# A change to a kernel

A Trainium2 kernel in raw Bass. Each change is traced through the code before it is run; then its result is given, and at the end why.

## The inputs

The reference program's inputs, by name, type and shape:

~~~text
L0_attn_hidden_states: float32 [16, 512, 256]
L0_attn_qkv_w: float32 [768, 256]
L0_attn_q_norm_w: float32 [256]
L0_attn_k_norm_w: float32 [256]
L0_attn_lr_proj_w: float32 [12, 256]
L0_attn_lr_proj_b: float32 [12]
L0_attn_w0: float32 [4, 128, 64]
L0_attn_w1: float32 [4, 64, 128]
L0_attn_w2: float32 [4, 128, 64]
L0_ffn_centroids: float32 [16, 256]
L0_ffn_expert_biases: float32 [16]
L0_ffn_Wr: float32 [16, 256, 256]
L0_ffn_br: float32 [16, 256]
L0_ffn_Ws: float32 [2, 256, 256]
L0_ffn_bs: float32 [2, 256]
L1_attn_gamma: float32 [256]
L1_attn_w_qkv: float32 [256, 3072]
L1_attn_w_out: float32 [1024, 256]
L1_ffn_weight: float32 [256, 256]
L1_ffn_alpha: float32 [1]
L1_ffn_bias: float32 [256]
~~~

## The kernel

This version passes the check below. Parts that the changes do not touch are left out, as marked.

~~~python
from contextlib import ExitStack
import concourse.bass as bass
from concourse import mybir
F32 = mybir.dt.float32
F32R = mybir.dt.float32r
ALU = mybir.AluOpType
ACT = mybir.ActivationFunctionType
AX = mybir.AxisListType
P = 128
D = 256
KD = D // P
NE = 16
NS = 2
FH, FD, FM = 4, 64, 128
H, DH = 16, 64
S = 512
TB = S // P
HP = H // 2
U = 2
GU = TB // U
TOP = 2
class Step:
    def __init__(self, reg, scale, const):
        self.reg, self.scale, self.const = reg, scale, const
# ... lines 25 to 31 left out
    def times(self, per, k=0):
        base = per * self.const + k
        return base if self.reg is None else self.reg * (self.scale * per) + base
def after(eng, sem, per, step, k):
    value = step.times(per, k)
# ... lines 37 to 47 left out
class Kept:
    def __init__(self, nc, ctx, tiles):
        def sb(name, shape, dt=F32):
            return ctx.enter_context(nc.sbuf_tensor(name, shape, dt))
# ... lines 52 to 54 left out
        self.alpha_bc = sb("alpha_bc", [P, 1])
class Sorted:
    def __init__(self, nc, ctx, tiles):
        def sb(name, shape, dt=F32):
            return ctx.enter_context(nc.sbuf_tensor(name, shape, dt))
# ... lines 60 to 64 left out
def need(eng, sem, per, n, k):
    if per * n + k > 0 and n >= 0:
        eng.wait_ge(sem, per * n + k)
def route(nc, io, rows, part, region, jobs, kept, order, raw, raw_in):
    x_dram = io["x"].rearrange("(g t p) d -> g p t d", t=TB, p=P)
    GN = x_dram.shape[0]
    NU = GN * GU
    XR, XN, XT = 3, 5, 7
    spare = rows.shape[0] - NE * region
    with ExitStack() as ctx:
        def sb(name, shape, dt=F32):
            return ctx.enter_context(nc.sbuf_tensor(f"{name}_a", shape, dt))
        def sem(name):
            return ctx.enter_context(nc.semaphore(f"{name}_a"))
        def bank(name, n=1):
            return ctx.enter_context(nc.psum_tensor(f"{name}_a", [P, n, 512], F32))
# ... lines 81 to 99 left out
        before = sb("before", [P, P], F32R)
# ... lines 101 to 103 left out
        power = sb("power", [P, 2, 12])
        eps = sb("eps", [P, 8])
# ... lines 106 to 113 left out
        stats = sb("stats", [P, 2, TB, 6])
        mv = sb("mv", [P, 2, TB, 2])
        rstd = sb("rstd", [P, 2, 3, TB])
# ... lines 117 to 127 left out
        acc = sb("acc", [P, 2, U, D])
# ... lines 129 to 145 left out
        psB = bank("psB")
        psC = bank("psC")
        small_in = [sem(f"small_in{i}") for i in range(8)]
        x_in = [sem(f"x_in{i}") for i in range(XR)]
        stored = [sem(f"stored{i}") for i in range(2)]
        sent = [sem(f"sent{i}") for i in range(XN)]
        (const_in, const_pool, const_dve, split_act, split_dve, tern_dve, tern_pe, ln_dve, ln_pool, ln_act, t_pe,
         t_act, t_dve, r_pe, r_act, r_dve, z_pool, zs_dve, zq_dve, q_pe, q_act, q_dve, g_pe, g_act, g_dve, g_pool, b_pe, b_act,
         rt_dve, rt_act, c_pe, tb_dve, tb_in, ends_in) = map(sem, (
# ... lines 155 to 168 left out
        def _(sp):
            def load_x(g):
                if g < GN:
# ... lines 172 to 186 left out
            sp.dma_start(kept.alpha_bc[:], io["alpha"].partition_broadcast(P)).then_inc(const_in, 16)
            sp.wait_ge(const_pool, POOL_CONST)
# ... lines 189 to 195 stand in the diff
                if v % 2 == 0 and v >= -4:
                    load_x((v + 4) // 2 + XR)
# ... lines 198 to 201 left out
                if v == NU:
# ... lines 203 to 206 left out
            for r in range(XN):
                sp.wait_ge(sent[r], 16 * TOP * TB * len(range(r, GN, XN)))
            for e in range(NE):
                at = sp.value_load(ends_u[0:1, e:e + 1], min_val=0, max_val=NE * region - P)
                sp.dma_start(rows[bass.ds(at, P), :], zeros[:]).then_inc(ends_in, 16)
            sp.wait_ge(ends_in, 16 * (NE + spare // P))
            sp.wait_ge(tb_in, 32)
            for r in range(2):
                sp.wait_ge(stored[r], 16 * (NU // 2))
        @block.gpsimd
        def _(g):
            own = [0]
            def const(ins):
                ins.then_inc(const_pool, 1)
# ... lines 221 to 247 left out
            def hidden_low(u, p):
                c = 2 * u + p
                need(g, g_act, 2, c, 2)
                g.tensor_tensor(hd[1][:, u % 2, p], th[:, c % 2], hd[0][:, u % 2, p].bitcast(F32),
                                ALU.subtract).then_inc(g_pool, 1)
            def scatter(v, which):
                q, first = (v - 1) // 2, TB * ((v - 1) % 2)
                if 0 <= q < GN:
                    need(g, rt_dve, ROUTE, q, ROUTE)
                    for i in which:
                        t, k = (first + i) // TOP, (first + i) % TOP
                        n = q * TB + t
                        g.indirect_dma_start(out=rows[:, :], out_offset=bass.IndirectOffsetOnAxis(
                            ap=kept.place[:, k, n:n + 1], axis=0), in_=xn[:, q % XN, t], in_offset=None).then_inc(sent[q % XN], 16)
            for v in steps:
                f2 = v + 2
                if 0 <= f2 < NU:
                    need(g, zs_dve, 1, f2, 1)
                    need(g, zq_dve, 3, f2 - 4, 1)
                    g.tensor_tensor(sums[:, f2 % 4, :, FH:FH + 1], sums[:, f2 % 4, :, FH:FH + 1], eps[:, 4:4 + U].unsqueeze(2),
                                    ALU.add).then_inc(z_pool, 1)
# ... lines 269 to 285 stand in the diff
        @block.scalar
        def _(a):
            a.wait_ge(small_in[IN_Q], 16)
            a.activation(wq[0][:], raw_q[:], ACT.Copy).then_inc(split_act, 1)
            def rest_of_weights():
                for w, source, i in ((w0, raw_0, IN_0), (w2, raw_2, IN_2)):
                    a.wait_ge(small_in[i], 16)
                    a.activation(w[0][:], source[:], ACT.Copy).then_inc(split_act, 1)
                a.wait_ge(small_in[IN_1], 16)
                a.activation(w1[0][:], raw_1[:], ACT.Copy, scale=0.5).then_inc(split_act, 1)
                a.wait_ge(tern_dve, 4)
                a.activation(wshare[0][:], mean_s[:], ACT.Copy).then_inc(split_act, 1)
                a.wait_ge(tern_dve, 6)
                a.wait_ge(const_pool, POOL_CONST)
                a.activation(bshare[0:1, :], mean_b[:], ACT.Copy).then_inc(split_act, 1)
            def hidden_tanh(u, p):
# ... lines 302 to 305 left out
                a.activation(th[:, c % 2], psG[:, :, 0:U * P], ACT.Tanh, scale=0.5).then_inc(g_act, 1)
            def hidden_high(u, p):
                c = 2 * u + p
                need(a, g_dve, 2, c, 2)
                need(a, b_pe, 1, u - 2, 1)
                a.activation(hd[0][:, u % 2, p], th[:, c % 2], ACT.Copy).then_inc(g_act, 1)
            for v in steps:
                f1, f3, f4 = v + 1, v + 3, v + 4
                if 0 <= v < NU:
                    hidden_tanh(v, 0)
                if 0 <= f4 < NU:
                    need(a, t_pe, 1, f4, 1)
                    need(a, b_pe, 1, f4 - XT, 1)
# ... lines 319 to 324 stand in the diff
                    need(a, r_act, 3, f3 - 2, 2)
                    for t in range(U):
                        a.activation(junk[:, f3 % 2, t], psR[:, t, 0:D], ACT.Square, scale=float(D) ** -0.5,
                                     accum_out=sums[:, f3 % 4, t, FH:FH + 1]).then_inc(r_act, 1)
                if 0 <= v < NU:
                    hidden_tanh(v, 1)
                if 0 <= f3 < NU:
# ... lines 332 to 334 left out
                if 0 <= f1 < NU:
                    need(a, q_pe, 1, f1, 1)
                    need(a, g_pe, 2, f1 - 2, 2)
# ... lines 338 to 351 stand in the diff
                        need(a, t_pe, 1, GU * (g - XN) + GU - 1, 1)
                    for t in range(TB):
                        a.activation(xn[:, g % XN, t], x[:, g % XR, t], ACT.Identity, bias=rstd[:, g % 2, 2, t:t + 1],
                                     scale=rstd[:, g % 2, 1, t:t + 1]).then_inc(ln_act, 1)
                q = (v + 2) // 2
                if v % 2 == 0 and 0 <= q < GN:
# ... lines 358 to 362 left out
        def _(v_):
            v = v_
            own = [0]
            def chain(ins):
                ins.then_inc(tern_dve, 1)
                own[0] += 1
                v.wait_ge(tern_dve, own[0])
            def rest_of_weights():
# ... lines 371 to 382 left out
                v.scalar_tensor_tensor(out=w1[1][:], in0=raw_1[:], scalar=0.5, in1=w1[0][:].bitcast(F32),
                                       op0=ALU.mult, op1=ALU.subtract).then_inc(split_dve, 1)
# ... lines 385 to 398 left out
            def hidden_product(u, p):
                c = 2 * u + p
                need(v, g_act, 2, c, 1)
                v.scalar_tensor_tensor(out=th[:, c % 2], in0=th[:, c % 2], scalar=1.0, in1=psG[:, :, 0:U * P],
                                       op0=ALU.add, op1=ALU.mult).then_inc(g_dve, 1)
                need(v, g_dve, 2, c, 1)
                v.tensor_tensor(th[:, c % 2], th[:, c % 2], psG[:, :, U * P:2 * U * P], ALU.mult).then_inc(g_dve, 1)
            def route_op(q, k, ins):
                ins.then_inc(rt_dve, 1)
# ... lines 408 to 447 left out
            def tables(ins):
                ins.then_inc(tb_dve, 1)
                last[0] += 1
                v.wait_ge(tb_dve, last[0])
            def make_tables():
# ... lines 453 to 463 left out
                v.tensor_reduce(jobs_f[:, 0], upto[:, 0], AX.X, ALU.add).then_inc(tb_dve, 1)
                v.tensor_tensor(upto[:, 1], upto[:, 0], in_tiles(tiles_f[:, 0], 2), ALU.mult).then_inc(tb_dve, 1)
# ... lines 466 to 471 left out
                v.scalar_tensor_tensor(out=jobs_u[:, 1], in0=jobs_f[:, 1], scalar=-float(P), in1=jobs_f[:, 2],
                                       op0=ALU.mult, op1=ALU.add).then_inc(tb_dve, 1)
            for s in steps:
# ... lines 475 to 481 left out
                if 0 <= f1 < NU:
                    need(v, z_pool, 2, f1, 2)
                    root = roots[:, f1 % 4]
                    v.scalar_tensor_tensor(out=qs[:, f1 % 4, 0], in0=root[:, :, FH:FH + 1].to_broadcast([P, U, FH]),
                                           scalar=1e-5, in1=root[:, :, 0:FH], op0=ALU.mult, op1=ALU.add).then_inc(zq_dve, 1)
                    need(v, zq_dve, 3, f1, 1)
                    v.reciprocal(qs[:, f1 % 4, 1], qs[:, f1 % 4, 0]).then_inc(zq_dve, 1)
                    need(v, zq_dve, 3, f1, 2)
                    need(v, q_pe, 1, f1 - 2, 1)
                    v.tensor_tensor(qn[:, f1 % 2].rearrange("p t (h d) -> p (t h) d", h=FH),
                                    qw[:, f1 % 3].rearrange("p t (h d) -> p (t h) d", h=FH),
                                    qs[:, f1 % 4, 1].rearrange("p t h -> p (t h)").unsqueeze(2).to_broadcast([P, U * FH, FD]),
                                    ALU.mult).then_inc(zq_dve, 1)
                if 0 <= f3 < NU:
# ... lines 496 to 498 left out
                    at = f3 % GU * U
                    v.tensor_tensor(qw[:, f3 % 3], psR[:, :, 0:D], in_tiles(qw_bc[:], U), ALU.mult).then_inc(r_dve, 1)
                    v.tensor_tensor(score[:, f3 // GU % 2, at:at + U], psR[:, :, D:D + NE], in_tiles(ebias_bc[:], U),
                                    ALU.add).then_inc(r_dve, 1)
                if s % 2 == 1 and 0 <= (s + 1) // 2 < GN:
                    choose((s + 1) // 2)
                if s % 2 == 0 and 0 <= s // 2 < GN:
# ... lines 506 to 511 stand in the diff
                                    ALU.add).then_inc(zs_dve, 1)
                if 0 <= f1 < NU:
                    need(v, q_act, 1, f1, 1)
                    v.tensor_tensor(qt[1][:, f1 % 2].rearrange("p a b c -> p (a b c)"), psQ[:, 0],
                                    qt[0][:, f1 % 2].rearrange("p a b c -> p (a b c)").bitcast(F32), ALU.subtract).then_inc(q_dve, 1)
                if s % 2 == 0 and 0 <= (s + 6) // 2 < GN:
                    g = (s + 6) // 2
                    v.wait_ge(x_in[g % XR], 16 * (g // XR + 1))
                    for t in range(TB):
                        v.bn_stats(stats[:, g % 2, t], x[:, g % XR, t]).then_inc(ln_dve, 1)
                    need(v, ln_dve, 9, g, 4)
                    need(v, ln_pool, 2, g - 2, 1)
                    for t in range(TB):
                        v.bn_aggr(mv[:, g % 2, t], stats[:, g % 2, t]).then_inc(ln_dve, 1)
                q = (s + 2) // 2
                if s % 2 == 0 and 0 <= q < GN:
# ... lines 528 to 538 stand in the diff
                                   (order.pick[:], masks[:, 0]), (rank_up[:], counts_i[:, 0:NE]),
                                   (ebase[:], counts_i[:, NE:2 * NE]), (jcol[:], counts_i[:, 2 * NE:2 * NE + 4])):
# ... lines 541 to 550 left out
                if s == NU - 1:
                    make_tables()
        @block.tensor
        def _(pe):
# ... lines 555 to 574 left out
            for v in steps:
# ... lines 576 to 578 left out
                if 0 <= f4 < NU:
                    g = f4 // GU
                    at = f4 % GU * U
# ... lines 582 to 601 left out
                if 0 <= f1 < NU:
                    need(pe, zq_dve, 3, f1, 3)
                    need(pe, q_dve, 1, f1 - 1, 1)
                    for p in range(FH // 2):
                        for t in range(U):
                            at = (p * U + t) * P
# ... lines 608 to 647 left out
def experts(nc, io, rows, results, region, jobs, early, kept, order, raw, raw_in):
    with ExitStack() as ctx:
        def sb(name, shape, dt=F32):
            return ctx.enter_context(nc.sbuf_tensor(f"{name}_e", shape, dt))
        def sem(name):
            return ctx.enter_context(nc.semaphore(f"{name}_e"))
        def bank(name, n=1):
            return ctx.enter_context(nc.psum_tensor(f"{name}_e", [P, n, 512], F32))
# ... lines 656 to 665 left out
        psY = bank("psY", 3)
# ... lines 667 to 736 left out
        def _(v):
# ... lines 738 to 744 left out
            for n in range(PAIRS + 1):
# ... lines 746 to 749 left out
                if m >= 0 and m % 2 == 1:
# ... lines 751 to 753 left out
                    v.tensor_copy(ys[:, m % 4].rearrange("p a b -> p (a b)"), psY[:, m % 3]).then_inc(y_dve, 1)
        @block.tensor
        def _(pe):
            def turn(n):
                if n < PAIRS:
# ... lines 759 to 762 left out
                    for t in range(U):
                        j = n * U + t
                        for k in range(KD):
                            at = (t * KD + k) * P
# ... lines 767 to 770 left out
            for n in range(PAIRS):
# ... lines 772 to 778 left out
                for t in range(U):
                    j = n * U + t
                    at = pe.value_load(order.table[0:1, j:j + 1], min_val=0, max_val=(NE - 1) * D)
# ... lines 782 to 790 left out
def phase_b(nc, io, xT_hi, xT_lo, base_dram, results, part_dram, early, kept):
    B = base_dram.shape[0]
    NH = B * H
# ... lines 794 to 797 left out
    with ExitStack() as ctx:
        def sb(name, shape, dt=F32):
            return ctx.enter_context(nc.sbuf_tensor(f"{name}_b", shape, dt))
        def sem(name):
            return ctx.enter_context(nc.semaphore(f"{name}_b"))
        inverse_dram = nc.dram_tensor("inverse_dram", [2, 2, S], F32, kind="Internal").ap()
        def bank(name, n=1):
            return ctx.enter_context(nc.psum_tensor(f"{name}_b", [P, n, 512], F32))
# ... lines 806 to 813 left out
        vals = [sb("vals_hi", [P, TB, H, DH + 1], F32R), sb("vals_lo", [P, TB, H, DH], F32R)]
# ... lines 815 to 820 left out
        acc = sb("acc", [P, TB, D])
# ... lines 822 to 825 left out
        fsum = sb("fsum", [P, 3, D])
        fx = sb("fx", [P, D])
        fy = sb("fy", [P, 2, TOP, D])
        fr = sb("fr", [P, D])
        ft = [sb(f"ft_{p}", [P, KD, P], F32R) for p in ("hi", "lo")]
# ... lines 831 to 837 stand in the diff
        psX = bank("psX")
        psY = bank("psY")
        w_in = [early.k_in] + [sem(f"w_in{i}") for i in range(1, 8)]
        (w_act, w_dve, ready, const_dve, kq_pe, kq_act, kq_dve, dup_k, dup_q, sn_pe, mx_dve, mt_pe, mr_dve,
         st_pe, exp_act, ph_act, ph_dve, pl_pool, pv_pe, nm_act, nm_dve, nm_pool, inv_out, inv_in, ot_act, ot_pool, v_pe, v_act, v_dve, o_pe, o_dve) = map(sem, (
             "w_act", "w_dve", "ready", "const_dve", "kq_pe", "kq_act", "kq_dve", "dup_k", "dup_q", "sn_pe",
             "mx_dve", "mt_pe", "mr_dve", "st_pe", "exp_act", "ph_act", "ph_dve", "pl_pool", "pv_pe", "nm_act", "nm_dve", "nm_pool", "inv_out", "inv_in", "ot_act",
             "ot_pool", "v_pe", "v_act", "v_dve", "o_pe", "o_dve"))
        spread_in = [sem(f"spread_in{j}") for j in range(2)]
        base_in = [sem(f"base_in{j}") for j in range(TB // U)]
        out_st = [sem(f"out_st{j}") for j in range(TB // U)]
# ... lines 849 to 857 stand in the diff
        wqkv_v = io["w_qkv"].rearrange("(k p) n -> p k n", p=P)
        for which, half in ((1, 0), (0, 0), (2, 0), (2, 1), (1, 1), (0, 1)):
            first = which * H * DH + half * S
# ... lines 861 to 867 left out
        STAGES = [flat(outs[:]), flat(pf[:, 0]), flat(pf[:, 1]), flat(inverse[:]), flat(acc[:])]
        def staged(c):
            return STAGES[c % len(STAGES)].rearrange("p (a b) -> p a b", a=chunks[c][0].shape[1])
        def value_slots(part, t, half):
# ... lines 872 to 893 stand in the diff
        def pair_at(g, d):
            return Step(g.reg, HP, (g.const + d) // 2)
        def unit(g):
            kind, d, number = UNITS[g.const % H]
            b = batch(g, d)
            if kind == "F" and number == 0 and b.const == B:
                return kind, b, number
            return (kind, b, number) if b.within(0, B) else None
        def former(g):
            for d in range(1, H):
                if unit(g + -d) is not None:
                    return unit(g + -d)
# ... lines 906 to 909 left out
        def q_unit(g):
            p = pair_at(g, 2)
# ... lines 912 to 918 stand in the diff
            def load_weights(c):
                sp.dma_start(staged(c), chunks[c][0]).then_inc(w_in[c], 16)
# ... lines 921 to 923 left out
            def load_base(b, j):
                after(sp, out_st[j], 16, b + -1, 16)
                sp.wait_ge(base_out[b.const % 2], 16 * TB * (b.const // 2 + 1))
                sp.dma_start(acc[:, U * j:U * j + U], base_dram[b.const, :, U * j:U * j + U, :]).then_inc(base_in[j], 16)
            def fetch(g):
                if g.const % H in LOADS:
                    n = ahead(g, LOADS[g.const % H])
                    if n is not None:
# ... lines 932 to 938 stand in the diff
                u = unit(g + -1)
                if u is None or u[0] != "F":
                    return
                n = TB * u[1].const + u[2]
                if n < NT:
                    at = slice(n % TB * P, (n % TB + 1) * P)
                    need(sp, f_act, 1, n, 1)
                    sp.dma_start(xT_hi[n // TB, :, :, at], ft[0][:].bitcast(F32)).then_inc(ft_out, 16)
                    need(sp, f_dve, 1, n, 1)
                    sp.dma_start(xT_lo[n // TB, :, :, at], ft[1][:].bitcast(F32)).then_inc(ft_out, 16)
                if n > 0:
                    m = n - 1
                    need(sp, fb_dve, 1, m, 1)
                    sp.dma_start(base_dram[m // TB, :, m % TB, :], fsum[:, m % 3]).then_inc(base_out[m // TB % 2], 16)
            def spread_sums(g):
                m = g + -1
                if m.within(0, NH):
# ... lines 956 to 962 left out
            def step(g):
# ... lines 964 to 975 left out
                if g.const % H == 12 and batch(g, 1).within(0, B):
                    after(sp, kq_pe, 2, pair_at(g, 2), 2)
                    sp.wait_ge(ft_out, 32 * TB * (batch(g, 1).const + 1))
# ... lines 979 to 1002 left out
                if b is not None:
                    after(sp, o_dve, OS, b, OS // 2 + j + 1)
                    sp.dma_start(out_dram[b.const, j], acc[:, U * j:U * j + U]).then_inc(out_st[j], 16)
                b, j = last_unit(g + -1)
                if b is not None and (b + 1).within(0, B):
                    load_base(b + 1, j)
                fetch(g)
            sp.dma_start(fbias_bc[:], io["fbias"].partition_broadcast(P)).then_inc(bias_in, 16)
# ... lines 1011 to 1014 left out
        def _(pool):
            identity = otf[:, 0:P]
# ... lines 1017 to 1025 stand in the diff
            def step(g):
                def low(c):
                    if c == 0:
# ... lines 1029 to 1031 left out
                    pool.tensor_tensor(pp[1][:, c], pf[:, c], pp[0][:, c].bitcast(F32), ALU.subtract).then_inc(pl_pool, 1)
                if g.const % H in GATHERS:
# ... lines 1034 to 1051 stand in the diff
                    pool.tensor_tensor(ot[1][:, p.slot(HP)], otf[:], ot[0][:, p.slot(HP)].bitcast(F32),
                                       ALU.subtract).then_inc(ot_pool, 1)
                if g.within(0, NH):
                    low(0)
                p = pair_at(g, -4)
                if g.const % 2 == 0 and p.within(0, NP):
                    after(pool, inv_in, 32, p, 32)
                    after(pool, nm_act, 4, p, 4)
                    after(pool, ot_pool, 1, p + -1, 1)
# ... lines 1061 to 1066 stand in the diff
            def split_high(c):
                src, (hi, lo), scaled = chunks[c]
# ... lines 1069 to 1071 left out
                if scaled:
                    for k in range(KD):
                        a.activation(hi[:, k], staged(c)[:, k], ACT.Copy, scale=gamma1[:, k:k + 1]).then_inc(w_act, 1)
                else:
                    a.activation(hi, staged(c), ACT.Copy).then_inc(w_act, KD)
            def step(g):
# ... lines 1078 to 1081 left out
                def high():
                    after(a, exp_act, 2, g, 1)
                    after(a, pv_pe, 2, g + -1, 1)
                    a.activation(pp[0][:, 0], pf[:, 0], ACT.Copy).then_inc(ph_act, 1)
                def values_high():
                    if unit(g) is not None and unit(g)[0] == "V":
                        kind, b, number = unit(g)
                        half, t = number // TB, number % TB
                        after(a, v_pe, 8, b, number + 1)
                        after(a, pv_pe, 2, Step(b.reg, H, (b.const - 1) * H + half * 8 + 7), 2)
                        if number == 0 and b.reg is None and b.const == 0:
                            a.wait_ge(ready, READY)
                        a.activation(value_slots(0, t, half), value_heads(psY[:, 0]), ACT.Copy).then_inc(v_act, 1)
                here, p = g.within(0, NH), q_unit(g)
                if g.reg is None and g.const == 0:
                    a.wait_ge(w_dve, KD * len(chunks))
                n = tile_at(g, 0)
# ... lines 1099 to 1106 stand in the diff
                        if n > 0:
                            a.wait_ge(ft_out, 32 * n)
                        a.activation(ft[0][:].rearrange("p a b -> p (a b)"), psY[:, 0, 0:D], ACT.Copy).then_inc(f_act, 1)
                def part(dst, j, scale):
                    a.activation(dst[0:DH, 2 * p.slot(2) + j], psX[j * DH:(j + 1) * DH, 0], ACT.Copy,
                                 scale=scale).then_inc(kq_act, 1)
                if p is not None:
# ... lines 1114 to 1116 left out
                    part(kA, 1, 1.0)
                if here:
# ... lines 1119 to 1124 stand in the diff
                    mine, other = slice(j * DH, (j + 1) * DH), slice((1 - j) * DH, (1 - j) * DH + 1)
                    values, total = slice(0, DH), slice(DH, DH + 1)
                    after(a, pv_pe, 2, m, 2)
                    after(a, nm_pool, 1, q + -2, 1)
                    a.activation(inverse[other, r], psV[total, m.slot(2)], ACT.Copy).then_inc(nm_act, 1)
                    a.activation(outs[mine, r], psV[values, m.slot(2)], ACT.Copy).then_inc(nm_act, 1)
                if p is not None:
# ... lines 1132 to 1135 left out
                if g.const % 2 == 0 and done.within(0, NP):
                    after(a, nm_pool, 1, done, 1)
                    if done.slot(HP) < HP // 2:
                        after(a, o_pe, OS, batch(g + -4, -1), OS // 2)
                    else:
# ... lines 1141 to 1147 stand in the diff
            for_steps(a, step)
        @block.vector
        def _(v):
            v.memset(kB[DH:DH + TB].bitcast(F32), 1.0).then_inc(const_dve, 1)
            v.wait_ge(gamma_in, 16 * KD)
            v.tensor_scalar(gamma1[:], gamma1[:], 1.0, None, ALU.add).then_inc(const_dve, 1)
            v.wait_ge(const_dve, 2)
            def split_low(c):
                src, (hi, lo), scaled = chunks[c]
                if scaled:
                    for k in range(KD):
                        v.wait_ge(w_act, KD * c + k + 1)
                        v.scalar_tensor_tensor(out=lo[:, k], in0=staged(c)[:, k], scalar=gamma1[:, k:k + 1],
                                               in1=hi[:, k].bitcast(F32), op0=ALU.mult,
# ... lines 1162 to 1165 left out
            def step(g):
                p = q_unit(g)
                def low(dst, hi, j, k, scale):
                    slot = 2 * p.slot(2) + j
                    after(v, kq_act, 4, p, k)
                    v.scalar_tensor_tensor(out=dst(slot), in0=psX[j * DH:(j + 1) * DH, 0], scalar=scale,
                                           in1=hi[0:DH, slot].bitcast(F32), op0=ALU.mult,
                                           op1=ALU.subtract).then_inc(kq_dve, 1)
                if p is not None:
# ... lines 1175 to 1181 left out
                if n.within(0, NH):
                    maximum(0)
                if n.within(0, NH):
                    maximum(1)
                if g.within(0, NH):
# ... lines 1187 to 1207 stand in the diff
                        after(v, mt_pe, 1, n, 1)
                        v.tensor_tensor(qB[DH:DH + TB, n.slot(4)].rearrange("r (t p) -> r t p", t=TB),
                                        psN[0:TB, 0, 0:P].unsqueeze(1).to_broadcast([TB, TB, P]),
                                        own_tile[:].unsqueeze(2).to_broadcast([TB, TB, P]), ALU.mult).then_inc(mr_dve, 1)
                def q_low(j):
                    if p is not None:
# ... lines 1214 to 1218 left out
                if unit(g) is not None:
                    kind, b, number = unit(g)
                    if kind == "V":
                        half, t = number // TB, number % TB
                        after(v, v_act, 8, b, number + 1)
                        v.tensor_tensor(value_slots(1, t, half), value_heads(psY[:, 0]),
                                        value_slots(0, t, half).bitcast(F32), ALU.subtract).then_inc(v_dve, 1)
                    elif kind == "O":
# ... lines 1227 to 1232 left out
                        here = acc[:, U * j:U * j + U]
                        v.tensor_tensor(here, psY[:, 0].rearrange("p (t n) -> p t n", t=U), here, ALU.add).then_inc(o_dve, 1)
                    else:
                        k = TB * b.const + number
                        if k < NT:
                            need(v, f_act, 1, k, 1)
                        else:
                            need(v, f_pe, 1, k, 1)
# ... lines 1241 to 1247 stand in the diff
                            if k > 0:
# ... lines 1249 to 1283 stand in the diff
            v.wait_ge(ready, READY)
            v.tensor_copy(ident[:], otf[:, 0:P]).then_inc(const_dve, 1)
            for_steps(v, step)
        @block.tensor
        def _(pe):
# ... lines 1289 to 1293 left out
            pe.wait_ge(ready, READY)
# ... lines 1295 to 1439 left out
def two_layers(nc, **io):
    N = io["x"].shape[0]
    B = N // S
# ... lines 1443 to 1450 left out
    base = nc.dram_tensor("base_dram", [B, P, TB, D], F32, kind="Internal").ap()
    with ExitStack() as ctx:
        early = Early(nc, ctx)
        kept = Kept(nc, ctx, N // P)
# ... lines 1455 to 1483 left out
def kernel(**inputs):
# ... lines 1485 to 1490 left out
    for name, value in lay_out(inputs).items():
        value = np.ascontiguousarray(value)
# ... lines 1493 to 1498 left out
~~~

## The check

Each version is built for the chip and then run in the instruction-level simulator with its race detector on. The run must end, and the outputs must be finite and agree with the reference within bounds. A version can fail by a data race, a semaphore race, a deadlock, NaN or inf, wrong values, a read of memory that it has not written, or a refusal by the build. The simulator fills memory that was never written with NaN and refuses most reads of bytes that still belong to an earlier tile.

## Change 1, to the kernel above

~~~diff
--- before.py
+++ after.py
@@ -189,7 +189,7 @@
             for i in range(spare // P):
                 sp.dma_start(rows[NE * region + i * P:NE * region + (i + 1) * P, :], zeros[:]).then_inc(ends_in, 16)
             for v in steps:
-                u = v - 1
+                u = v - 2
                 if 0 <= u < NU:
                     need(sp, b_act, 1, u, 1)
                     sp.dma_start(part[u], acc[:, u % 2]).then_inc(stored[u % 2], 16)
@@ -269,17 +269,17 @@
                     need(g, z_pool, 2, f2, 1)
                     g.tensor_tensor(roots[:, f2 % 4].rearrange("p a b -> p (a b)"), sums[:, f2 % 4].rearrange("p a b -> p (a b)"),
                                     power[:, 1, 0:U * (FH + 1)], ALU.pow).then_inc(z_pool, 1)
-                scatter(v, (0, 1))
-                if 0 <= v < NU:
-                    hidden_low(v, 0)
-                scatter(v, (2,))
-                if v % 2 == 0 and 0 <= (v + 6) // 2 < GN:
-                    a = (v + 6) // 2
+                if v % 2 == 1 and 0 <= (v + 5) // 2 < GN:
+                    a = (v + 5) // 2
                     need(g, ln_dve, 9, a, 8)
                     need(g, ln_act, TB, a - 2, TB)
                     g.tensor_tensor(rstd[:, a % 2, 0], mv[:, a % 2, :, 1], eps[:, 0:TB], ALU.add).then_inc(ln_pool, 1)
                     need(g, ln_pool, 2, a, 1)
                     g.tensor_tensor(rstd[:, a % 2, 1], rstd[:, a % 2, 0], power[:, 0, 0:TB], ALU.pow).then_inc(ln_pool, 1)
+                scatter(v, (0, 1))
+                if 0 <= v < NU:
+                    hidden_low(v, 0)
+                scatter(v, (2,))
                 scatter(v, (3,))
                 if 0 <= v < NU:
                     hidden_low(v, 1)
@@ -319,6 +319,12 @@
                     a.activation(xt[0][:, f4 % XT].rearrange("p a b c -> p (a b c)"), psT[:, 0], ACT.Copy).then_inc(t_act, 1)
                 if 0 <= v < NU:
                     hidden_high(v, 0)
+                u = v - 2
+                if 0 <= u < NU:
+                    need(a, b_pe, 1, u, 1)
+                    if u >= 2:
+                        a.wait_ge(stored[u % 2], 16 * (u // 2))
+                    a.activation(acc[:, u % 2].rearrange("p a b -> p (a b)"), psB[:, 0], ACT.Copy).then_inc(b_act, 1)
                 if 0 <= f3 < NU:
                     need(a, r_pe, 1, f3, 1)
                     need(a, z_pool, 2, f3 - 4, 2)
@@ -338,14 +344,8 @@
                     a.activation(qt[0][:, f1 % 2].rearrange("p a b c -> p (a b c)"), psQ[:, 0], ACT.Copy).then_inc(q_act, 1)
                 if 0 <= v < NU:
                     hidden_high(v, 1)
-                u = v - 1
-                if 0 <= u < NU:
-                    need(a, b_pe, 1, u, 1)
-                    if u >= 2:
-                        a.wait_ge(stored[u % 2], 16 * (u // 2))
-                    a.activation(acc[:, u % 2].rearrange("p a b -> p (a b)"), psB[:, 0], ACT.Copy).then_inc(b_act, 1)
-                if v % 2 == 0 and 0 <= (v + 6) // 2 < GN:
-                    g = (v + 6) // 2
+                if v % 2 == 1 and 0 <= (v + 5) // 2 < GN:
+                    g = (v + 5) // 2
                     need(a, ln_dve, 9, g, 9)
                     if g >= XN:
                         a.wait_ge(sent[g % XN], 16 * TOP * TB * (g // XN))
@@ -506,6 +506,11 @@
                     settle_places(s // 2)
                 if 0 <= s < NU:
                     hidden_product(s, 1)
+                if s % 2 == 1 and 0 <= (s + 5) // 2 < GN:
+                    g = (s + 5) // 2
+                    need(v, ln_pool, 2, g, 2)
+                    v.scalar_tensor_tensor(out=rstd[:, g % 2, 2], in0=mv[:, g % 2, :, 0], scalar=-1.0, in1=rstd[:, g % 2, 1],
+                                           op0=ALU.mult, op1=ALU.mult).then_inc(ln_dve, 1)
                 if 0 <= f3 < NU:
                     need(v, r_act, 3, f3, 3)
                     v.tensor_reduce(sums[:, f3 % 4, :, 0:FH], z2[:, f3 % 2].rearrange("p t (h d) -> p t h d", h=FH), AX.X,
@@ -528,11 +533,6 @@
                     highest(q)
                 if s % 2 == 1 and 0 <= (s + 1) // 2 < GN:
                     choose_second((s + 1) // 2)
-                if s % 2 == 0 and 0 <= (s + 6) // 2 < GN:
-                    g = (s + 6) // 2
-                    need(v, ln_pool, 2, g, 2)
-                    v.scalar_tensor_tensor(out=rstd[:, g % 2, 2], in0=mv[:, g % 2, :, 0], scalar=-1.0, in1=rstd[:, g % 2, 1],
-                                           op0=ALU.mult, op1=ALU.mult).then_inc(ln_dve, 1)
                 if s == -6:
                     v.wait_ge(const_pool, POOL_CONST)
                     for to, of in ((before[:], masks[:, 1]), (behind[:], masks[:, 2]), (every[:], masks[:, 3]),
@@ -831,7 +831,7 @@
         fbias_bc = sb("fbias_bc", [P, D])
         columns = sb("columns", [P, 32])
         power, eps, stats = columns[:, 0:2], columns[:, 2:3], columns[:, 4:10]
-        mv, root, fac = [columns[:, at:at + 2 * n].rearrange("p (r n) -> p r n", r=2) for at, n in ((10, 2), (14, 3), (20, 6))]
+        mv, root, fac = [columns[:, at:at + 2 * n].rearrange("p (r n) -> p r n", r=2) for at, n in ((10, 3), (16, 2), (20, 4))]
         psN = bank("psN", 2)
         psS = bank("psS", 2)
         psV = bank("psV", 2)
@@ -849,9 +849,9 @@
         base_out = [sem(f"base_out{r}") for r in range(2)]
         gathered = [sem(f"gathered{r}") for r in range(2)]
         sums_in = [sem(f"sums_in{r}") for r in range(3)]
-        s_dve, s_pool, fr_act, f_pe, f_act, f_dve, fb_dve, fb2_dve, ft_out, fx_in, bias_in = map(sem, (
-            "s_dve", "s_pool", "fr_act", "f_pe", "f_act", "f_dve", "fb_dve", "fb2_dve", "ft_out", "fx_in", "bias_in"))
-        READY = 8
+        s_dve, s_pool, fr_act, f_pe, f_act, f_dve, fb_dve, fb2_dve, fx_pool, ft_out, fx_in, bias_in = map(sem, (
+            "s_dve", "s_pool", "fr_act", "f_pe", "f_act", "f_dve", "fb_dve", "fb2_dve", "fx_pool", "ft_out", "fx_in", "bias_in"))
+        READY = 7
         def flat(ap):
             return ap.rearrange("p a b -> p (a b)")
         chunks = []
@@ -872,22 +872,22 @@
             return vals[part][:, t, half * HP:(half + 1) * HP, 0:DH]
         def value_heads(ap):
             return ap.rearrange("p (h d) -> p h d", h=HP)
-        UNITS = {0: ("V", 0, 3), 1: ("F", 1, 0), 2: ("V", 0, 4), 3: ("V", 0, 5), 4: ("F", 1, 1), 5: ("V", 0, 6),
-                 6: ("V", 0, 7), 7: ("F", 1, 2), 8: ("O", -1, 2), 9: ("F", 1, 3), 10: ("O", -1, 3),
-                 11: ("O", 0, 0), 12: ("O", 0, 1), 13: ("V", 1, 0), 14: ("V", 1, 1), 15: ("V", 1, 2)}
+        UNITS = {0: ("V", 0, 3), 1: ("F", 1, 0), 2: ("O", -1, 1), 3: ("F", 1, 1), 4: ("V", 0, 4), 5: ("V", 0, 5),
+                 6: ("V", 0, 6), 7: ("V", 0, 7), 8: ("O", -1, 2), 9: ("F", 1, 2), 10: ("O", -1, 3),
+                 11: ("F", 1, 3), 12: ("O", 0, 0), 13: ("V", 1, 0), 14: ("V", 1, 1), 15: ("V", 1, 2)}
         OS = 2 * (TB // U)
-        FIRST = {1: 0, 4: 1, 7: 2, 9: 3}
-        SD = 11
+        FIRST = {1: 0, 3: 1, 9: 2, 11: 3}
+        SD = 8
         def tile_at(g, d):
             k = g.const + d
             if k % H not in FIRST:
                 return None
             n = TB * (k // H + 1) + FIRST[k % H]
             return n if 0 <= n < NT else None
-        GATHERS = {10: (0, 0), 11: (0, 1), 12: (1, 0), 13: (1, 1), 0: (2, 0), 1: (2, 1), 3: (3, 0), 4: (3, 1)}
-        LOADS = {12: 0, 15: 1, 2: 2, 5: 3}
+        GATHERS = {9: (0, 0), 10: (0, 1), 11: (1, 0), 12: (1, 1), 1: (2, 0), 2: (2, 1), 3: (3, 0), 4: (3, 1)}
+        LOADS = {12: 0, 14: 1, 3: 2, 6: 3}
         def ahead(g, i):
-            n = TB * (g.const // H + (2 if g.const % H >= 10 else 1)) + i
+            n = TB * (g.const // H + (2 if g.const % H >= 9 else 1)) + i
             return n if 0 <= n < NT else None
         def batch(g, d=0):
             return Step(g.reg, 1, g.const // H + d)
@@ -912,7 +912,7 @@
             return p if g.const % 2 == 0 and p.within(0, NP) else None
         block = ctx.enter_context(nc.Block())
         def for_steps(eng, step):
-            for g in range(-22, NH + 11):
+            for g in range(-24, NH + 11):
                 step(Step(None, H, g))
         @block.sync
         def _(sp):
@@ -932,7 +932,7 @@
                         if n >= 3:
                             m = n - 3
                             sp.wait_ge(base_out[m // TB % 2], 16 * (TB * (m // TB // 2) + m % TB + 1))
-                        need(sp, s_dve, SD, n - 1, 1)
+                        need(sp, fx_pool, 1, n - 1, 1)
                         sp.dma_start(fsum[:, n % 3], part_dram[n // U, :, n % U]).then_inc(sums_in[n % 3], 16)
                         sp.dma_start(fx[:], x_dram[n]).then_inc(fx_in, 16)
             def put(g):
@@ -1017,9 +1017,9 @@
             pool.memset(identity, 0.0).then_inc(ready, 1)
             pool.memset(own_tile[:], 0.0).then_inc(ready, 1)
             pool.memset(vals[0][:, :, :, DH:DH + 1].bitcast(F32), 1.0).then_inc(ready, 1)
-            for tile, value in ((power[:, 0:1], -0.5), (power[:, 1:2], 0.5), (eps, 1e-5)):
+            for tile, value in ((power, 0.5), (eps, 1e-5)):
                 pool.memset(tile, value).then_inc(ready, 1)
-            pool.wait_ge(ready, 6)
+            pool.wait_ge(ready, 5)
             for tile, width in ((identity, P), (own_tile[:], TB)):
                 pool.affine_select(out=tile, in_=tile, compare_op=ALU.not_equal, fill=1.0, base=0,
                                    pattern=[[-1, width]], channel_multiplier=1).then_inc(ready, 1)
@@ -1034,18 +1034,15 @@
                     i, k = GATHERS[g.const % H]
                     n = ahead(g, i)
                     if n is not None:
-                        need(pool, s_dve, SD, n - 2, 3)
+                        need(pool, s_dve, SD, n - 2, 2)
                         pool.indirect_dma_start(out=fy[:, n % 2, k], out_offset=None, in_=results[:, :],
                                                 in_offset=bass.IndirectOffsetOnAxis(ap=kept.place[:, k, n:n + 1], axis=0)
                                                 ).then_inc(gathered[n % 2], 16)
-                n = tile_at(g, 2)
+                n = tile_at(g, 4)
                 if n is not None:
-                    need(pool, s_dve, SD, n, 5)
-                    need(pool, s_dve, SD, n - 2, SD)
-                    pool.tensor_tensor(root[:, n % 2, 2:3], mv[:, n % 2, 1:2], eps, ALU.add).then_inc(s_pool, 1)
-                    need(pool, s_pool, 3, n, 1)
-                    pool.tensor_tensor(root[:, n % 2, 0:1], root[:, n % 2, 2:3], power[:, 0:1], ALU.pow).then_inc(s_pool, 1)
-                    pool.tensor_tensor(root[:, n % 2, 1:2], mv[:, n % 2, 1:2], power[:, 1:2], ALU.pow).then_inc(s_pool, 1)
+                    pool.wait_ge(sums_in[n % 3], 16 * (n // 3 + 1))
+                    pool.wait_ge(fx_in, 16 * (n + 1))
+                    pool.tensor_tensor(fsum[:, n % 3], fsum[:, n % 3], fx[:], ALU.add).then_inc(fx_pool, 1)
                 p = pair_at(g, -5)
                 if g.const % 2 == 1 and p.within(0, NP):
                     after(pool, ot_act, 1, p, 1)
@@ -1061,6 +1058,13 @@
                     pool.tensor_tensor(otf[:], outs[:, p.slot(2)], inverse[:, p.slot(2)], ALU.mult).then_inc(nm_pool, 1)
                 if g.within(0, NH):
                     low(1)
+                n = tile_at(g, 3)
+                if n is not None:
+                    need(pool, s_dve, SD, n, 4)
+                    need(pool, s_dve, SD, n - 2, SD)
+                    pool.tensor_tensor(mv[:, n % 2, 2:3], mv[:, n % 2, 1:2], eps, ALU.add).then_inc(s_pool, 1)
+                    need(pool, s_pool, 2, n, 1)
+                    pool.tensor_tensor(root[:, n % 2], mv[:, n % 2, 1:3], power, ALU.pow).then_inc(s_pool, 1)
             for_steps(pool, step)
         @block.scalar
         def _(a):
@@ -1099,8 +1103,8 @@
                 if n is not None:
                     need(a, s_dve, SD, n, SD)
                     need(a, f_pe, 1, n - 1, 1)
-                    a.activation(fr[:], fsum[:, n % 3], ACT.Identity, bias=fac[:, n % 2, 4:5],
-                                 scale=fac[:, n % 2, 3:4]).then_inc(fr_act, 1)
+                    a.activation(fr[:], fsum[:, n % 3], ACT.Identity, bias=fac[:, n % 2, 2:3],
+                                 scale=fac[:, n % 2, 0:1]).then_inc(fr_act, 1)
                 def rows_high():
                     if n is not None:
                         need(a, f_pe, 1, n, 1)
@@ -1119,6 +1123,7 @@
                     exp(0)
                     high()
                     exp(1)
+                rows_high()
                 m = g + -1
                 if m.within(0, NH):
                     q, r, j = pair_at(m, 0), pair_at(m, 0).slot(2), m.const % 2
@@ -1141,7 +1146,6 @@
                         after(a, o_pe, OS, batch(g + -4), 0)
                     a.activation(ot[0][:, done.slot(HP)], otf[:], ACT.Copy).then_inc(ot_act, 1)
                 values_high()
-                rows_high()
                 if g.reg is None:
                     for c in SPLITS.get(g.const, ()):
                         split_high(c)
@@ -1187,21 +1191,21 @@
                     after(v, exp_act, 2, g, 2)
                     after(v, pv_pe, 2, g + -1, 2)
                     v.tensor_copy(pp[0][:, 1], pf[:, 1]).then_inc(ph_dve, 1)
-                m = tile_at(g, 1)
+                m = tile_at(g, 2)
                 if m is not None:
-                    f = fac[:, m % 2]
-                    need(v, s_pool, 3, m, 3)
+                    f, scale = fac[:, m % 2], float(D) ** -0.5
+                    need(v, s_pool, 2, m, 2)
                     need(v, fr_act, 1, m - 2, 1)
-                    v.tensor_tensor(f[:, 0:1], root[:, m % 2, 0:1], root[:, m % 2, 1:2], ALU.mult).then_inc(s_dve, 1)
+                    need(v, fb2_dve, 1, m - 2, 1)
+                    both = root[:, m % 2]
+                    v.scalar_tensor_tensor(out=both[:, 0:1], in0=both[:, 1:2], scalar=1e-12 * scale, in1=both[:, 0:1],
+                                           op0=ALU.mult, op1=ALU.max).then_inc(s_dve, 1)
+                    need(v, s_dve, SD, m, 5)
+                    v.reciprocal(f[:, 0:2], both).then_inc(s_dve, 1)
                     need(v, s_dve, SD, m, 6)
-                    v.tensor_scalar(f[:, 1:2], f[:, 0:1], 1e-12 * float(D) ** -0.5, None, ALU.max).then_inc(s_dve, 1)
-                    need(v, s_dve, SD, m, 7)
-                    v.reciprocal(f[:, 2:3], f[:, 1:2]).then_inc(s_dve, 1)
-                    v.tensor_scalar(f[:, 5:6], f[:, 1:2], kept.alpha_bc[:, 0:1], None, ALU.mult).then_inc(s_dve, 1)
-                    need(v, s_dve, SD, m, 8)
-                    v.tensor_tensor(f[:, 3:4], f[:, 2:3], root[:, m % 2, 0:1], ALU.mult).then_inc(s_dve, 1)
-                    need(v, s_dve, SD, m, 10)
-                    v.scalar_tensor_tensor(out=f[:, 4:5], in0=mv[:, m % 2, 0:1], scalar=-1.0, in1=f[:, 3:4],
+                    v.scalar_tensor_tensor(out=f[:, 3:4], in0=both[:, 0:1], scalar=kept.alpha_bc[:, 0:1], in1=f[:, 1:2],
+                                           op0=ALU.mult, op1=ALU.mult).then_inc(s_dve, 1)
+                    v.scalar_tensor_tensor(out=f[:, 2:3], in0=mv[:, m % 2, 0:1], scalar=-1.0, in1=f[:, 0:1],
                                            op0=ALU.mult, op1=ALU.mult).then_inc(s_dve, 1)
                 def row():
                     if n.within(0, NH):
@@ -1241,7 +1245,7 @@
                         if k > 0:
                             kk = k - 1
                             base = fsum[:, kk % 3]
-                            ins = v.scalar_tensor_tensor(out=base, in0=psY[:, 0, D:2 * D], scalar=fac[:, kk % 2, 5:6],
+                            ins = v.scalar_tensor_tensor(out=base, in0=psY[:, 0, D:2 * D], scalar=fac[:, kk % 2, 3:4],
                                                          in1=base, op0=ALU.mult, op1=ALU.add)
                             ins.then_inc(fb2_dve, 1)
                         if k < NT:
@@ -1249,35 +1253,35 @@
                                 v.wait_ge(ft_out, 32 * k)
                             v.tensor_tensor(ft[1][:].rearrange("p a b -> p (a b)"), psY[:, 0, 0:D],
                                             ft[0][:].rearrange("p a b -> p (a b)").bitcast(F32), ALU.subtract).then_inc(f_dve, 1)
-                        if k > 0:
-                            if kk == 0:
-                                v.wait_ge(bias_in, 16)
-                            need(v, fb2_dve, 1, kk, 1)
-                            v.tensor_tensor(base, base, fbias_bc[:], ALU.add).then_inc(fb_dve, 1)
                 if g.const % 2 == 1:
                     row()
+                if unit(g) is not None and unit(g)[0] == "F":
+                    k = TB * unit(g)[1].const + unit(g)[2]
+                    if k > 0:
+                        if k == 1:
+                            v.wait_ge(bias_in, 16)
+                        need(v, fb2_dve, 1, k - 1, 1)
+                        v.tensor_tensor(fsum[:, (k - 1) % 3], fsum[:, (k - 1) % 3], fbias_bc[:], ALU.add).then_inc(fb_dve, 1)
                 done = pair_at(g, -3)
                 if g.const % 2 == 1 and done.within(0, NP):
                     for j in range(2):
                         after(v, spread_in[j], 16, done, 16)
                     r = done.slot(2)
                     v.reciprocal(spread[:, r], spread[:, r]).then_inc(nm_dve, 1)
-                m = tile_at(g, 3)
+                m = tile_at(g, 4)
                 if m is not None:
                     total = fsum[:, m % 3]
-                    v.wait_ge(sums_in[m % 3], 16 * (m // 3 + 1))
-                    v.wait_ge(fx_in, 16 * (m + 1))
-                    v.tensor_tensor(total, total, fx[:], ALU.add).then_inc(s_dve, 1)
+                    need(v, fx_pool, 1, m, 1)
                     v.wait_ge(gathered[m % 2], 16 * TOP * (m // 2 + 1))
                     for k in range(TOP):
-                        need(v, s_dve, SD, m, k + 1)
+                        need(v, s_dve, SD, m, k)
                         v.scalar_tensor_tensor(out=total, in0=fy[:, m % 2, k], scalar=kept.share[k][:, m:m + 1],
                                                in1=total, op0=ALU.mult, op1=ALU.add).then_inc(s_dve, 1)
+                    need(v, s_dve, SD, m, 2)
+                    v.bn_stats(stats, total).then_inc(s_dve, 1)
                     need(v, s_dve, SD, m, 3)
-                    v.bn_stats(stats, total).then_inc(s_dve, 1)
-                    need(v, s_dve, SD, m, 4)
-                    need(v, s_pool, 3, m - 2, 3)
-                    v.bn_aggr(mv[:, m % 2], stats).then_inc(s_dve, 1)
+                    need(v, s_pool, 2, m - 2, 2)
+                    v.bn_aggr(mv[:, m % 2, 0:2], stats).then_inc(s_dve, 1)
                 if g.reg is None:
                     for c in SPLITS.get(g.const, ()):
                         split_low(c)
~~~

### Trace

1. The diff, in order.
- SP, route: the store of `acc[:, u % 2]` moves from `u = v - 1` to `u = v - 2` (`b_act`, `stored`).
- Pool, route: the `rstd` add and pow move from even `v`, `(v + 6) // 2`, to odd `v`, `(v + 5) // 2`, ahead of the scatters.
- ACT, route: the `psB` copy moves to `u = v - 2`, after `hidden_high(v, 0)`; the layer-norm pass moves to odd `v`.
- Vector, route: the `rstd[..., 2]` product moves to odd `s`.
- phase_b: `columns` is re-cut into `mv` 3, `root` 2, `fac` 4 wide; `fx_pool` is added; `READY` 8 to 7.
- `UNITS`, `FIRST`, `SD` (11 to 8), `GATHERS`, `LOADS`, `ahead` and the first step (-22 to -24) change.
- SP `fetch` waits on `fx_pool`. Pool sets one power, adds `fx`, and forms both roots in one pow.
- ACT reads `fac` columns 2 and 0, and `rows_high` is called earlier.
- Vector forms the factors at `tile_at(g, 2)` with a new `fb2_dve` wait, delays the bias add, and accumulates rows at `tile_at(g, 4)`.

2. Route, layer norm. For g=0: `bn_stats` and `bn_aggr` at s=-6 bring `ln_dve` to 8. Pool at v=-5 waits for 8 and brings `ln_pool` to 2. Vector at s=-5 waits for 2 and makes `ln_dve` 9; ACT at v=-5 waits for 9. For g=1: statistics at s=-4 reach 17, and the product at s=-3 gives 18. The count stays at nine per group, with no interleaving. A middle group, g=5: ACT at v=5 waits for `sent[0]` >= 128, eight scatters of q=0, issued by Pool at v=1 and v=2. Its `t_pe` wait is for unit 1. Pool reuses `rstd[:, a % 2]` after `ln_act` for a-2. These close.

3. Route, `psB` copy. Could the last unit be lost? u=NU-1 now needs v=NU+1, and SP later waits `16 * (NU // 2)` on both `stored` semaphores. The end of `steps` stands in a left-out line. PE's order of the b group against `g_pe` of (v, 0) is also left out. Neither can be settled, so neither carries the verdict. On the printed side SP stores u after `b_act` u, and ACT reuses the slot after `stored[u % 2]` >= `16 * (u // 2)`, which is the count of earlier stores in that slot.

4. Column layout. `stats` is 4:10, `mv` 10:16, `root` 16:20, `fac` 20:28, within 32 columns. `power` is columns 0:2, written by one memset; `eps` is column 2. `ready` counts three memsets plus two, then two affine_selects: 5 and 7. The wait for 5 and `READY = 7` agree.

5. Arithmetic. `root` holds sqrt(var) and sqrt(var+eps). The first becomes max(1e-12 * scale * sqrt(var+eps), sqrt(var)). `f[0]` is its reciprocal, which equals the old rstd / max(rstd * sqrt(var), c). `f[2]` is -mean * f[0], and `f[3]` is alpha * both0 / sqrt(var+eps), the old column 5. ACT and the `fb2_dve` instruction read the new columns. Values agree.

6. `s_dve` count. Two accumulates, `bn_stats`, `bn_aggr` make 4; max 5, reciprocal 6, two products 8. That matches `SD = 8` and Pool's wait for 4. Where two tiles are two steps apart, factors of tile n and accumulates of n+1 fall in one step; the factor block is printed first, so the order of counts holds. The same-engine reads wait for 5 and 6, as the Trainium skill's Vector page requires for a read after a write.

7. Loads. `LOADS` gives n=0 at g=-20, n=1 at -18, n=2 at -13, n=3 at -10. Tiles 0 to 3 have F steps -15, -13, -7, -5, so Pool's `fx` adds are at -19, -17, -11, -9. Load 1 waits for `fx_pool` 1 (g=-19), load 2 for 2 (-17), load 3 for 3 (-11): no later Pool step is needed. The gather for n=0 starts at g=-23, inside the new range. It closes.

8. The new wait `need(v, fb2_dve, 1, m - 2, 1)`. Which step issues the increment that it wants? `fac[:, m % 2]` is shared by m and m-2, and the reader of `fac[:, kk % 2, 3:4]` runs in unit F of k = kk+1. For kk = m-2 that is unit F of tile m-1. The factors of m are made at step f(m)-2.
- m=0 at g=-17: n=-2, skipped. m=1 at g=-15: n=-1, skipped.
- m=2 at g=-9: wait for 1. Unit F with k=1 ran at g=-13 and gave 1. Met.
- m=3: `tile_at(-7, 2)` has k=-5, -5 % 16 = 11, `FIRST` gives 3, n = 4 * (-1 + 1) + 3 = 3. The wait is for 1*1+1 = 2.

9. Who brings `fb2_dve` to 2? `unit(-7)`: -7 % 16 = 9, `("F", 1, 2)`, batch -1+1 = 0, so k=2 and kk=1. Its `ins.then_inc(fb2_dve, 1)` is the second increment. It is on Vector in the same step g=-7, under `if unit(g) is not None:`, printed after the factor block and after `def q_low`. The Vector queue is strict FIFO by the Trainium skill's PSUM page, so the wait stands in front of the only instruction that can meet it.

10. Could another increment meet it? The only printed `fb2_dve` increment is the one in unit F; the delayed bias add waits on `fb2_dve` but increments `fb_dve`. Units between -13 and -7 are kinds O and V (steps 4 to 8 of the table), with no F. The count remains 1. NT is at least 4, since there are TB=4 tiles per batch, so m=3 always exists. The old table had F at 7 and 9 with factors one step ahead: m=3 at position 8, after unit 7, and no such wait.

11. Remaining moves. `rows_high()` on ACT sits after `exp(1)` and still follows `f_pe` n; Vector's F unit waits `f_act` k. The bias add waits for `fb2_dve` k, the increment issued earlier in its own step. SP's `put` waits for `fb_dve` m one step later. No earlier certain fault shows here.

12. Weighing. The certain fault is Vector waiting at g=-7 for `fb2_dve` >= 2 ahead of its own increment. It holds on every schedule, because both are on one in-order engine. Other engines then stop behind `s_dve` and `f_dve`. The unresolved end of `steps` in route would, if it failed, also leave a wait unmet. Forecast: the run does not end, a deadlock.

Verdict before the run: it deadlocks (chance of passing: 3 in 100).

### Result

The version deadlocked.

~~~text
DeadlockException: Deadlock detected!
simulate(): machine quiescent with 16 timeline(s) still parked — deadlock:
  Core 0: DVE waits for an instruction of its own.
  Core 0: DVE is stuck at I-26439 (TensorScalarPtr, kernel.py:1201): fb2_dve_b (Sem237) is
~~~

## Trying a fix

Steps 8 and 9 of the trace found this fault. The message's `TensorScalarPtr` at kernel.py:1201, stuck on `fb2_dve_b` (Sem237), is likely the first factor instruction for m=3, held at g=-7 by the new `fb2_dve` wait; the message is cut after "is". A repair needs slot separation: deleting the wait would overwrite `fac` of m=1 before its reader, so three slots are used.

~~~diff
--- before.py
+++ after.py
@@ -832,5 +832,6 @@
         columns = sb("columns", [P, 32])
         power, eps, stats = columns[:, 0:2], columns[:, 2:3], columns[:, 4:10]
-        mv, root, fac = [columns[:, at:at + 2 * n].rearrange("p (r n) -> p r n", r=2) for at, n in ((10, 3), (16, 2), (20, 4))]
+        mv, root, fac = [columns[:, at:at + r * n].rearrange("p (r n) -> p r n", r=r)
+                         for at, r, n in ((10, 2, 3), (16, 2, 2), (20, 3, 4))]
         psN = bank("psN", 2)
         psS = bank("psS", 2)
@@ -1104,6 +1105,6 @@
                     need(a, s_dve, SD, n, SD)
                     need(a, f_pe, 1, n - 1, 1)
-                    a.activation(fr[:], fsum[:, n % 3], ACT.Identity, bias=fac[:, n % 2, 2:3],
-                                 scale=fac[:, n % 2, 0:1]).then_inc(fr_act, 1)
+                    a.activation(fr[:], fsum[:, n % 3], ACT.Identity, bias=fac[:, n % 3, 2:3],
+                                 scale=fac[:, n % 3, 0:1]).then_inc(fr_act, 1)
                 def rows_high():
                     if n is not None:
@@ -1194,8 +1195,8 @@
                 m = tile_at(g, 2)
                 if m is not None:
-                    f, scale = fac[:, m % 2], float(D) ** -0.5
+                    f, scale = fac[:, m % 3], float(D) ** -0.5
                     need(v, s_pool, 2, m, 2)
                     need(v, fr_act, 1, m - 2, 1)
-                    need(v, fb2_dve, 1, m - 2, 1)
+                    need(v, fb2_dve, 1, m - 3, 1)
                     both = root[:, m % 2]
                     v.scalar_tensor_tensor(out=both[:, 0:1], in0=both[:, 1:2], scalar=1e-12 * scale, in1=both[:, 0:1],
@@ -1246,5 +1247,5 @@
                             kk = k - 1
                             base = fsum[:, kk % 3]
-                            ins = v.scalar_tensor_tensor(out=base, in0=psY[:, 0, D:2 * D], scalar=fac[:, kk % 2, 3:4],
+                            ins = v.scalar_tensor_tensor(out=base, in0=psY[:, 0, D:2 * D], scalar=fac[:, kk % 3, 3:4],
                                                          in1=base, op0=ALU.mult, op1=ALU.add)
                             ins.then_inc(fb2_dve, 1)
~~~

Factors of m now reuse the slot of m-3, whose last reader ran in unit F of m-2, an earlier step. For m=3 the wait is for 1, given at g=-13. The retained `fr_act` wait for m-2 also covers ACT's reader of m-3. `fac` takes columns 20:32, exactly filling 32. The chief risk is a second cycle through left-out PE waits, because `rows_high` and `UNITS` moved; the printed waits appear to close. Chance of passing: 83 in 100.

The patched version passed the check.

The run confirms that three slots with the `m - 3` wait remove the deadlock; the patched version was not run on a chip. The patch cures the fault and takes back no line's purpose, at the price of four more columns. The kept `fr_act` wait for `m - 2` is stricter than three slots need. "A repair needs slot separation" is too strong: placing the factor block after unit F would also order them (not run).

## Why change 1 failed

A wait on an in-order queue cannot be met by an instruction behind it. The rule rests on the run's message and on the Trainium skill's PSUM page, which makes the Vector queue strict FIFO. Before the change no such wait was needed: tile 3's factors were made at position 8, after unit F at 7 had read tile 1's and had waited for that `fb2_dve` count before its bias add. A chip would hang as well (not run), since the order lies in the program.

The trace in hindsight. The cause was reached. Steps 8 and 9 decided it, and they hold: the factor steps are -17, -15, -9, -7 and units F fall at -15, -13, -7, -5. Step 3 left the end of `steps` and the PE order of `g_pe` against `b_pe` open on left-out lines. The patched version keeps those route changes and passed, so for the check both doubts are settled. Step 12's mention of the end of `steps` as a possible second fault falls away with that.

To carry over. When a computation moves ahead of its consumer in a software-pipelined step and gains a slot-reuse wait on the same engine's semaphore, tabulate each wait's step against the step and printed position of the increment. If the wait comes first and no earlier increment meets it, give the buffer another slot and wait for the older tile that used it, or reorder the program so that the reader is issued before the computation.
